# A change to a kernel

A Trainium2 kernel in raw Bass. Each change is traced through the code before it is run; then its result is given, and at the end why.

## The inputs

The reference program's inputs, by name, type and shape:

~~~text
x: float32 [8, 128, 128]
ctx_768: float32 [8, 128, 96]
mask_BxS_bf1: bool [8, 128]
mask_BxS2_bf1: bool [8, 128]
mask_BxS2_bk0: bool [8, 128]
L0_attn_Wq: float32 [128, 1024]
L0_attn_Wk: float32 [128, 1024]
L0_attn_Wv: float32 [128, 1024]
L0_attn_Wo: float32 [1024, 128]
L0_xattn_Wq: float32 [128, 512]
L0_xattn_Wk: float32 [96, 512]
L0_xattn_Wv: float32 [96, 512]
L0_xattn_Wout: float32 [512, 128]
L0_xattn_bout: float32 [128]
L0_ffn_router_w: float32 [8, 128]
L0_ffn_w1: float32 [8, 128, 512]
L0_ffn_b1: float32 [8, 512]
L0_ffn_w2: float32 [8, 512, 128]
L0_ffn_b2: float32 [8, 128]
L1_attn_Wq: float32 [16, 128, 64]
L1_attn_Wk: float32 [16, 128, 64]
L1_attn_Wv: float32 [16, 128, 64]
L1_attn_proj_w: float32 [128, 1024]
L1_attn_proj_b: float32 [128]
L1_xattn_Wq: float32 [128, 128]
L1_xattn_Wk: float32 [96, 128]
L1_xattn_Wv: float32 [96, 128]
L1_xattn_W_film_in: float32 [128, 256]
L1_xattn_b_film_in: float32 [256]
L1_xattn_W_film_out: float32 [128, 256]
L1_xattn_b_film_out: float32 [256]
L1_xattn_g_norm_in: float32 [128]
L1_xattn_b_norm_in: float32 [128]
L1_xattn_g_norm_out: float32 [128]
L1_xattn_b_norm_out: float32 [128]
L1_xattn_g_ffn: float32 [128]
L1_xattn_b_ffn: float32 [128]
L1_xattn_W1: float32 [128, 512]
L1_xattn_b1: float32 [512]
L1_xattn_W2: float32 [512, 128]
L1_xattn_b2: float32 [128]
L1_xattn_log_dt: float32 [128]
L1_xattn_A_re: float32 [128, 64]
L1_xattn_A_im: float32 [128, 64]
L1_xattn_C_re: float32 [128, 64]
L1_xattn_C_im: float32 [128, 64]
L1_xattn_D_skip: float32 [128]
L1_xattn_mod_gate: float32 []
L1_ffn_wqkv: float32 [2, 128, 1536]
L1_ffn_q_scale: float32 [2, 64]
L1_ffn_k_scale: float32 [2, 64]
L1_ffn_wo: float32 [2, 512, 128]
L1_ffn_ln_g: float32 [2, 128]
L1_ffn_ln_b: float32 [2, 128]
L1_ffn_w1: float32 [2, 128, 682]
L1_ffn_b1: float32 [2, 682]
L1_ffn_w2: float32 [2, 341, 128]
L1_ffn_b2: float32 [2, 128]
L2_attn_Wq: float32 [128, 128]
L2_attn_bq: float32 [128]
L2_attn_Wk: float32 [128, 128]
L2_attn_bk: float32 [128]
L2_attn_Wv: float32 [128, 128]
L2_attn_bv: float32 [128]
L2_attn_Wo: float32 [128, 128]
L2_attn_bo: float32 [128]
L2_attn_rel_k_emb: float32 [257, 8]
L2_attn_rel_v_emb: float32 [257, 8]
L2_xattn_Wq: float32 [128, 128]
L2_xattn_Wk: float32 [96, 128]
L2_xattn_Wv: float32 [96, 128]
L2_xattn_Wo: float32 [128, 128]
L2_ffn_gate_w: float32 [128, 8]
L2_ffn_w1: float32 [8, 128, 512]
L2_ffn_w2: float32 [8, 512, 128]
L3_attn_Wq_down: float32 [128, 1024]
L3_attn_Wk_down: float32 [128, 1024]
L3_attn_Wv_down: float32 [128, 1024]
L3_attn_Wq_up_c: float32 [64, 4]
L3_attn_Wq_up_e: float32 [64, 4]
L3_attn_Wk_up_c: float32 [64, 4]
L3_attn_Wk_up_e: float32 [64, 4]
L3_attn_Wv_up: float32 [64, 8]
L3_attn_Wc: float32 [128, 128]
L3_xattn_ln_x_g: float32 [96]
L3_xattn_ln_x_b: float32 [96]
L3_xattn_ln_l_g: float32 [128]
L3_xattn_ln_l_b: float32 [128]
L3_xattn_qn_g: float32 [64]
L3_xattn_kn_g: float32 [64]
L3_xattn_Wq: float32 [128, 128]
L3_xattn_Wkv: float32 [256, 96]
L3_xattn_Wlkv: float32 [256, 128]
L3_xattn_Wo: float32 [128, 128]
L3_xattn_bo: float32 [128]
L3_ffn_w_g: float32 [128, 8]
L3_ffn_c_fc: float32 [8, 128, 512]
L3_ffn_c_proj: float32 [8, 512, 128]
~~~

## The kernel

This version passes the check below. Parts that the changes do not touch are left out, as marked.

~~~python
# ... lines 1 to 3 stand in the diff
from concourse import mybir
LAYERS = (0, 1, 2, 3, 4, 5, 6, 7, 8, 9, 10, 11)
ALU = mybir.AluOpType
ACT = mybir.ActivationFunctionType
F32 = mybir.dt.float32
BF16 = mybir.dt.bfloat16
AX_X = mybir.AxisListType.X
ds = bass.ds
P = 128
B = 8
PAIRS = B // 2
D = 128
CTX = 96
BANK = 512
BIG = 3.0e38
FAR = 2.0 ** 100
class Marks:
    def __init__(self, sem, names, base=0):
        self.sem, self.names, self.now, self.base = sem, list(names), 0, base
        self.last_turn, self.left_out = None, []
        assert len(set(self.names)) == len(self.names)
    def leave_out(self, turn, names):
        self.last_turn, self.left_out = turn, [n for n in names if n in self.names]
    def turn(self):
        return len(self.names)
    def credit(self, eng, upto=None):
        until = len(self.names) if upto is None else self.names.index(upto)
        if until > self.now:
            if self.now:
                eng.wait_ge(self.sem, self.now)
            eng.sem_inc(self.sem, until - self.now)
        self.now = until
    def mark(self, name):
        while self.now >= 2 * len(self.names) and self.names[self.now % len(self.names)] in self.left_out:
            self.now += 1
        assert self.names[self.now % len(self.names)] == name, (self.names[self.now % len(self.names)], name)
        self.now += 1
        return 1
    def at(self, name, it=0):
        place = self.names.index(name)
        if isinstance(it, int) and it == self.last_turn:
            place -= sum(n in self.left_out for n in self.names[:place])
        return (it + 1) * len(self.names) + (self.base + place + 1)
class Core:
# ... lines 48 to 55 left out
    def marks(self, name, names):
        return Marks(self.sem(name), names)
    def count(self, name):
        if name not in self.counts:
            self.counts[name] = Count(self.sem(name))
        self.counts[name].base = self.counts[name].raised
        return self.counts[name]
    def loop_marks(self, name, names, loops):
        count = self.count(name)
# ... lines 65 to 74 left out
        self.tensor, self.at = tensor, 0
# ... lines 76 to 85 left out
def layernorm_all(core, tag, src=None, out=None, outT=None, gain=None, bias=None, width=D,
                  turn=True):
    nc = core.nc
    src = core.x if src is None else src
# ... lines 90 to 93 left out
    V = core.ln_marks("dve", ["half"] + stats(0) + stats(1) + [f"xn{b}" for b in range(B)]
                      + (["out1"] if turn else []))
    G = core.ln_marks("pool", ["rstd0", "rstd1"])
    T = core.ln_marks("pe", [f"t{b}" for b in range(B)] if turn else [])
    A = core.ln_marks("act", ["out0"] if turn else [])
# ... lines 99 to 102 left out
            nc.vector.memset(ve[:, B:], -0.5).then_inc(V.sem, V.mark("half"))
# ... lines 104 to 127 left out
        def _(pool):
            for n, half in enumerate(HALVES):
                pool.wait_ge(V.sem, V.at(f"eps{n}", -1))
                rows = slice(half[0], half[-1] + 1)
                nc.gpsimd.tensor_tensor(rstd[:, rows], ve[:, rows], ve[:, B:B + len(half)], ALU.pow) \
                    .then_inc(G.sem, G.mark(f"rstd{n}"))
        @block.tensor
        def _(pe):
            for b in range(B if turn else 0):
                pe.wait_ge(V.sem, V.at(f"xn{b}", -1))
                nc.tensor.transpose(core.ps[b // 4][0:width, (b % 4) * P:(b % 4 + 1) * P], out[:, b, 0:width],
                                    core.ident[:, :]).then_inc(T.sem, T.mark(f"t{b}"))
# ... lines 140 to 143 left out
            act.wait_ge(T.sem, T.at("t3", -1))
# ... lines 145 to 151 left out
    def __init__(self, core, c, groups, keys, V, A, G, T, banks_s, banks_t, mask=None):
        self.core, self.nc, self.groups, self.keys = core, core.nc, groups, keys
        self.V, self.A, self.G, self.T = V, A, G, T
        self.banks_s, self.banks_t, self.mask = banks_s, banks_t, mask
        self.ahead = len(banks_s)
        self.hd = BANK // keys
        self.prob = c.take(self.ahead, BANK)
        self.probT = c.take(2, BANK)
        self.masked = c.take(self.ahead, BANK) if mask is not None else None
        self.top = c.take(self.ahead, self.hd)
        self.total = c.take(self.ahead, self.hd)
        self.inv = c.take(self.ahead, self.hd)
# ... lines 164 to 170 left out
            pe.wait_ge(self.V.sem, self.before(self.V, "mask", g - self.ahead, it))
        else:
            pe.wait_ge(self.A.sem, self.before(self.A, "exp", g - self.ahead, it))
        bank = self.core.ps[self.banks_s[u]]
# ... lines 175 to 177 left out
    def pe_scores_read(self, pe, it):
        m, name = (self.V, "mask") if self.mask is not None else (self.A, "exp")
        pe.wait_ge(m.sem, m.at(f"{name}{len(self.groups) - 1}", it))
# ... lines 181 to 183 left out
        src = self.core.ps[self.banks_s[u]][:, :]
# ... lines 185 to 198 left out
        src = self.masked[:, u, :] if self.mask is not None else self.core.ps[self.banks_s[u]][:, :]
# ... lines 200 to 204 left out
    def dve_recip(self, dve, it, g):
        u = g % self.ahead
        dve.wait_ge(self.A.sem, self.A.at(f"exp{g}", it))
        dve.wait_ge(self.G.sem, self.before(self.G, "norm", g - self.ahead, it))
        self.nc.vector.reciprocal(self.inv[:, u, :], self.total[:, u, :]) \
            .then_inc(self.V.sem, self.V.mark(f"inv{g}"))
# ... lines 211 to 216 left out
    def pe_turn(self, pe, it, g):
        pe.wait_ge(self.G.sem, self.G.at(f"norm{g}", it))
        pe.wait_ge(self.V.sem, self.before(self.V, "pT", g - 2, it))
        bank = self.core.ps[self.banks_t[g % 2]]
        for j in range(BANK // P):
            mm = self.nc.tensor.transpose(bank[:, j * P:(j + 1) * P], self.prob[:, g % self.ahead, j * P:(j + 1) * P],
                                          self.core.ident[:, :])
        mm.then_inc(self.T.sem, self.T.mark(f"t{g}"))
    def dve_copy(self, dve, it, g):
        u = g % 2
        dve.wait_ge(self.T.sem, self.T.at(f"t{g}", it))
        dve.wait_ge(self.T.sem, self.before(self.T, "o", g - 2, it))
        self.nc.vector.tensor_copy(self.probT[:, u, :], self.core.ps[self.banks_t[u]][:, :]) \
            .then_inc(self.V.sem, self.V.mark(f"pT{g}"))
# ... lines 231 to 250 left out
    def run_pe(self, pe, it, before_turns=None, before_values=None):
# ... lines 252 to 279 left out
    def run_pool(self, pool, it):
        for g in range(len(self.groups)):
            self.pool_norm(pool, it, g)
def for_heads(bias, n=4):
    return bias.unsqueeze(1).broadcast_to([bias.shape[0], n, bias.shape[1]])
def names_of(groups, masked, ahead):
    probe = Softmax.__new__(Softmax)
    probe.groups, probe.mask, probe.ahead = [None] * groups, (True if masked else None), ahead
    return probe.names()
def attention_by_pairs(core, tag, c, names, heads, make, wq, wk, wv, wo, src, rows, scale,
                       bq=None, bk=None, bv=None, bo=None, key_bias=None):
    nc, ps = core.nc, core.ps
    CH = 4
    Q_BANKS, K_BANKS, V_BANKS, Y_BANKS = (4, 5), (6, 7), (0, 1), (2, 3)
    qT, kT, v = c.take(CH, 2 * P), c.take(CH, 2 * P), c.take(2, BANK)
    src2, oT = c.take(2 * P), c.take(2, BANK)
# ... lines 296 to 300 left out
    V = core.marks(f"{tag}_dve", vs + ["q0", "q1", "v1", "x0", "x1"])
    A = core.marks(f"{tag}_act", as_ + ["k0", "k1", "oT0", "oT1", "v0"])
    G = core.marks(f"{tag}_pool", gs + ["src"] + (["bias"] if key_bias is not None else []))
    T = core.marks(f"{tag}_pe", ts[:cut] + ["q0", "q1", "k0", "k1"] + ts[cut:] + ["v0", "v1", "y0", "y1"])
    for m in (V, A, G, T):
        m.leave_out(PAIRS - 1, ["q0", "q1", "k0", "k1", "v0", "v1", "src", "bias"])
    sm = make(heads(qT, kT, v), V, A, G, T, pair_bias)
    def pair(a, it):
        return a[:, ds(it * (2 * P) + 2 * P, 2 * P)]
    def turns(eng, turn):
        with eng.Fori(0, PAIRS - 1) as it:
            turn(it, True)
        turn(PAIRS - 1, False)
    with nc.Block(tag, no_gpsimd_drain=True) as block:
# ... lines 315 to 318 left out
                    pool.wait_ge(T.sem, T.at("v1", it - 1))
                nc.gpsimd.tensor_copy(src2[:rows, :], pair(src[:rows], it)).then_inc(G.sem, G.mark("src"))
# ... lines 321 to 324 left out
                        .then_inc(G.sem, G.mark("bias"))
            def turn(it, more):
                sm.run_pool(pool, it)
                if more:
                    next_pair(it)
# ... lines 330 to 343 left out
                pe.wait_ge(G.sem, G.at("src", it))
# ... lines 345 to 353 left out
                    pe.wait_ge(A.sem, A.at("v0", it - 1))
                    pe.wait_ge(V.sem, V.at("v1", it - 1))
# ... lines 356 to 361 left out
                pe.wait_ge(V.sem, V.at("q1", it - 1))
                pe.wait_ge(A.sem, A.at("k1", it - 1))
# ... lines 364 to 383 left out
        def _(act):
            def keys_out(it):
                for half in range(2):
# ... lines 387 to 390 left out
                    else:
                        for i in range(2):
                            a = nc.scalar.activation(kT[:, 2 * half + i, :],
                                                     ps[K_BANKS[half]][:, i * 2 * P:(i + 1) * 2 * P], ACT.Identity,
                                                     bias=bk[:, 2 * half + i:2 * half + i + 1])
                    a.then_inc(A.sem, A.mark(f"k{half}"))
            def values_out(it):
                act.wait_ge(T.sem, T.at("v0", it))
                nc.scalar.copy(v[:, 0, :], ps[V_BANKS[0]][:, :]).then_inc(A.sem, A.mark("v0"))
# ... lines 400 to 416 left out
        def _(dve):
# ... lines 418 to 430 left out
                dve.wait_ge(T.sem, T.at("v1", it))
                nc.vector.tensor_copy(v[:, 1, :], ps[V_BANKS[1]][:, :]).then_inc(V.sem, V.mark("v1"))
            def turn(it, more):
                if key_bias is not None:
                    dve.wait_ge(G.sem, G.at("bias", it - 1))
# ... lines 436 to 439 left out
                for u in range(2):
                    dve.wait_ge(T.sem, T.at(f"y{u}", it))
                    xr = core.x[:, ds(it * 2 + u, 1), :].rearrange("p a d -> p (a d)")
# ... lines 443 to 449 left out
def layer_l0_xattn(core, tag, w):
    ps = core.ps
    H, K = 8, 64
    CH = H * K // P
    c = Carve(core.scratch)
    wq, wk, wv = w.take(H * K), w.take(H * K), w.take(H * K)
    wo, bo = w.take(CH, D), w.take(D)
    def heads(qT, kT, v):
        groups = []
        for u in range(2):
            for par in range(2):
                rows, tok = slice(K * par, K * par + K), slice(u * P, u * P + P)
# ... lines 462 to 471 left out
def small_groups(qT, kT, v, ps, o_banks):
    groups = []
    for u in range(2):
        for j in range(4):
            part, tok = slice(32 * j, 32 * j + 8), slice(u * P, u * P + P)
            groups.append(dict(
                q=[qT[part, i, tok] for i in range(4)], k=[kT[part, i, tok] for i in range(4)],
                v=[v[:, u, (4 * i + j) * 32:(4 * i + j + 1) * 32] for i in range(4)],
                o=[ps[o_banks[u]][32 * j:32 * j + 32, i * P:(i + 1) * P] for i in range(4)]))
    return groups
# ... lines 482 to 492 stand in the diff
        self.core, self.nc = core, core.nc
        self.src, self.out = core.x if src is None else src, core.xn if out is None else out
        self.halves = 0 if earlier is None else earlier.halves + 2
        counts = [core.count(f"norm_{n}") for n in self.EVENTS] if earlier is None else earlier.counts
        self.counts = counts
        self.stats, self.aggr, self.eps, self.rstd, self.xn, self.turned = counts
    def batch(self, count, b):
        return count.at(self.halves * (B // 2) + b)
    def half(self, count, h):
        return count.at(self.halves + h)
    def dve_stats(self, dve, h):
        nc, core, half = self.nc, self.core, B // 2
        st, mv, ve = core.ln_st, core.ln_mv, core.ln_ve
        for b in range(half * h, half * h + half):
            nc.vector.bn_stats(st[:, b, :], self.src[:, b, :]).then_inc(self.stats.sem, self.stats.up())
# ... lines 508 to 514 left out
        core, half = self.core, B // 2
# ... lines 516 to 520 left out
    def dve(self, dve):
        for h in range(2):
            self.dve_stats(dve, h)
        for h in range(2):
            self.dve_xn(dve, h)
    def pool(self, pool, h):
        core, half = self.core, B // 2
        pool.wait_ge(self.eps.sem, self.half(self.eps, h))
        rows = slice(half * h, half * h + half)
        self.nc.gpsimd.tensor_tensor(core.ln_rstd[:, rows], core.ln_ve[:, rows], core.ln_half[:, rows], ALU.pow) \
            .then_inc(self.rstd.sem, self.rstd.up())
    def pe(self, pe, h, bank):
        for b in range(B // 2 * h, B // 2 * (h + 1)):
            pe.wait_ge(self.xn.sem, self.batch(self.xn, b))
            t = self.nc.tensor.transpose(self.core.ps[bank][:, b % 4 * P:(b % 4 + 1) * P], self.out[:, b, :],
                                         self.core.ident[:, :])
        t.then_inc(self.turned.sem, self.turned.up())
class SmallHeads:
    STEPS = 2 * B
    EVENTS = ("scores", "tops", "shifted", "turned", "exped", "valued", "outs", "back", "inverse", "normed",
              "turned_out", "outT", "projected", "added")
    def __init__(self, core, c, wo, more=None, o=None):
        self.core, self.nc, self.wo = core, core.nc, wo
# ... lines 544 to 546 left out
        self.qT, self.km = c.take(B * P), c.take(4, B * P)
        self.vaug = c.take(B * 16, 9).rearrange("p (b h) d -> p b h d", h=16)
        self.shift, self.top = c.take(4, BANK), c.take(4, 4)
        self.prob = self.take_prob(c)
        m = more if more is not None else c
        self.oT, self.inv, self.o2 = m.take(BANK), m.take(2, 16), m.take(2, P)
# ... lines 553 to 561 left out
    def by_head(self, ap):
        return ap.rearrange("p (h k) -> p h k", h=4)
# ... lines 564 to 567 left out
    def pe_products(self, pe, p, start, stop):
        b = p // 2
        for n in (2 * p, 2 * p + 1):
            rows = slice(32 * (n % 4), 32 * (n % 4) + 32)
# ... lines 572 to 575 left out
    def pe_masks(self, pe, p, bias):
        for n in (2 * p, 2 * p + 1):
            on, mask = bias(p // 2, n % 4)
# ... lines 579 to 670 left out
    def act_exp(self, act, p, scale):
        for n in (2 * p, 2 * p + 1):
            act.wait_ge(self.turned.sem, self.turned.at(n))
            self.nc.scalar.activation(self.prob_of(n), self.by_head(self.core.ps[4 + n % 2][:, :]), ACT.Exp, scale=scale) \
                .then_inc(self.exped.sem, self.exped.up())
# ... lines 676 to 690 left out
    nc, ps, norm = core.nc, core.ps, NormInBlock(core)
    c = Carve(core.scratch)
    wq, wk, wv, wo, of_four = w.take(P), w.take(P), w.take(P), w.take(D), w.take(4)
    sm = SmallHeads(core, c, wo)
    keys = c.take(BANK)
    ones_set, keys_made, values_made, keys_out, keys_read, keys_out1, values_out, x_out, queries_made, queries_out = (
        core.count(n) for n in ("ones_set", "keys_made", "values_made", "keys_out", "keys_read",
                                                "keys_out1", "values_out", "x_out", "queries_made", "queries_out"))
    half = lambda h: slice(h * BANK, h * BANK + BANK)
# ... lines 700 to 770 left out
    nc, ps, norm = core.nc, core.ps, NormInBlock(core)
# ... lines 772 to 775 left out
    sm = SmallHeads(core, c, wc)
# ... lines 777 to 779 left out
    (ones_set, eff_made, eff_out, x_out, made, rotated, k_summed, q_summed, keys_out, values_made, values_out) = (
        core.count(n) for n in ("ones_set", "eff_made", "eff_out", "x_out", "made", "rotated",
                                                "k_summed", "q_summed", "keys_out", "values_made", "values_out"))
    half = lambda h: slice(h * BANK, h * BANK + BANK)
# ... lines 784 to 878 left out
        self.eng, self.chain, self.n = eng, chain, 0
# ... lines 880 to 886 left out
def mixture(core, tag, c, w1, w2, act_func, gates, b1=None, aside=None):
    nc, ps, x = core.nc, core.ps, core.x
# ... lines 889 to 893 left out
    V = core.loop_marks("mixture_dve", ["gate"] + [f"acc{n}" for n in range(U)], E // 2)
    A = core.loop_marks("mixture_act", (["bias"] if b1 is not None else []) + [f"h{n}" for n in range(U * HC)], E // 2)
    T = core.loop_marks("mixture_pe", [m for n in range(U) for m in [f"u{n * HC + i}" for i in range(HC)]
                                 + ([f"y{n - 1}"] if n else [])] + [f"y{U - 1}"], E // 2)
# ... lines 898 to 900 left out
        def _(sp):
            with sp.Fori(0, E // 2) as it:
                for s in range(2):
                    sp.wait_ge(T.sem, T.at(f"y{2 * s + 1}", it - 1))
                    sp.dma_start(wa[s], w1[ds(it * 2 + s, 1)].rearrange("e p f -> p (e f)")).then_inc(loads[s].sem, 16)
                    sp.dma_start(wb[s].rearrange("p c d -> p (c d)"),
                                 w2[ds(it * 2 + s, 1)].rearrange("e p f -> p (e f)")).then_inc(loads[s].sem, 16)
        @block.gpsimd
        def _(pool):
            if aside is not None:
                aside(pool)
# ... lines 912 to 1016 left out
        def _(pe):
            pe_logits(core, pe, tag, wr, logits_done)
        @block.scalar
        def _(act):
            act.wait_ge(shifted.sem, shifted.at(0))
            nc.scalar.activation(prob, prob, ACT.Exp).then_inc(exp_done.sem, exp_done.up())
# ... lines 1023 to 1057 left out
        def _(act):
            act.wait_ge(shifted.sem, shifted.at(0))
            nc.scalar.activation(prob, prob, ACT.Exp).then_inc(exp_done.sem, exp_done.up())
# ... lines 1061 to 1125 left out
        def _(act):
            act.wait_ge(shifted.sem, shifted.at(0))
            nc.scalar.activation(prob, prob, ACT.Exp).then_inc(exp_done.sem, exp_done.up())
# ... lines 1129 to 1153 left out
def layer_l0_attn(core, tag, w):
    nc, ps = core.nc, core.ps
    CH = 8
# ... lines 1157 to 1174 left out
    def bank(u, n):
        return ps[4 * u + n]
    with nc.Block(tag, no_gpsimd_drain=True) as block:
# ... lines 1178 to 1262 left out
        def _(dve):
            dve.sem_inc(V.sem, V.turn())
            dve.wait_ge(zeroed, 1)
            with dve.Fori(0, PAIRS) as it:
                for u in range(2):
                    dve.wait_ge(T.sem, T.at(f"k{u}", it))
                    for half, m in enumerate(("maxA", "maxB")):
                        nc.vector.tensor_reduce(top[:, u, 4 * half:4 * half + 4],
                                                bank(u, half)[:, :].rearrange("p (a b) -> p a b", a=4), AX_X,
                                                ALU.max, negate=True).then_inc(V.sem, V.mark(f"{m}{u}"))
                for u in range(2):
                    dve.wait_ge(A.sem, A.at(f"exp{u}", it))
                    nc.vector.reciprocal(inv[:, u, :], tot[:, u, :]).then_inc(V.sem, V.mark(f"inv{u}"))
                    dve.wait_ge(T.sem, T.at(f"t{u}", it))
                    nc.vector.tensor_copy(ekT[u][:, 0:BANK], bank(u, 2)[:, :]).then_inc(V.sem, V.mark(f"tA{u}"))
# ... lines 1278 to 1292 left out
                for u in range(2):
                    nc.vector.tensor_tensor(gg[u][:, 4:8, :], bank(u, 1)[:, :].rearrange("p (a b) -> p a b", a=4),
                                            inv[:, u, 4:8].unsqueeze(2).broadcast_to([P, 4, P]),
# ... lines 1296 to 1298 left out
                    nc.vector.tensor_copy(mm_[u], bank(u, 2)[:, 0:P]).then_inc(V.sem, V.mark(f"m{u}"))
                for u in range(2):
                    dve.wait_ge(T.sem, T.at(f"y{u}", it))
# ... lines 1302 to 1472 stand in the diff
    c = Carve(core.scratch)
    wqk, wvl = w.take(2 * P), w.take(P)
    wkc, wvc = w.take(P), w.take(P)
# ... lines 1476 to 1482 left out
    qT, kT, v = c.take(2, P), c.take(2, 2 * P), c.take(2, 2 * P)
    oT = c.take(2, P)
# ... lines 1485 to 1488 left out
    G = core.marks(f"{tag}_pool", ["copies", "root0", "root1"] + gs)
    T = core.marks(f"{tag}_pe", ["p0", "p1", "v", "tq0", "tq1"] + ts + ["y0", "y1"])
    groups = []
# ... lines 1492 to 1498 left out
    with nc.Block(f"{tag}_weights", no_gpsimd_drain=True) as block:
        @block.scalar
        def _(act):
            act.wait_ge(*core.w_loaded[tag])
        @block.vector
        def _(dve):
            dve.wait_ge(*core.w_loaded[tag])
# ... lines 1506 to 1856 left out
        def _(act):
            if outT is not None:
                act.wait_ge(s_pe.sem, s_pe.at(4))
                nc.scalar.copy(outT[:, 0:BANK], ps[1][:, :]).then_inc(s_act.sem, s_act.up())
def local_attention(core, tag, c, res, wqkv, wo, tables):
    nc, ps = core.nc, core.ps
    H, K = 8, 64
    A_BANKS, T_BANKS, QK_BANKS, O_BANKS = (0, 1), (2, 3), (4, 5), (6, 7)
# ... lines 1865 to 1904 left out
            def project(u, n):
                nc.tensor.matmul(ps[QK_BANKS[n]][:, :], core.xnT[:, u * P:(u + 1) * P],
                                 wqkv[:, n * BANK:(n + 1) * BANK], start=True, stop=True) \
                    .then_inc(qk_made.sem, qk_made.up())
# ... lines 1909 to 2078 left out
        def _(act):
            for n in range(2 * N):
                i, m = n % N, widths[n % N]
                act.wait_ge(pe_up.sem, pe_up.at(n))
                if n >= 2:
                    act.wait_ge(dve_gate.sem, dve_gate.at(n - 2))
                nc.scalar.activation(gl[0:m, n % 2, :], ps[2 * (n % 2) + 1][0:m, :], ACT.Gelu, bias=bg[0:m, i:i + 1]) \
                    .then_inc(act_gelu.sem, act_gelu.up())
# ... lines 2087 to 2098 left out
def layer_l1_ffn(core, tag, w):
    nc = core.nc
    DEPTH, HID, K = 2, 341, 64
# ... lines 2102 to 2117 left out
                def _(pe):
                    pe.wait_ge(*core.w_loaded[tag])
                @block.vector
                def _(dve):
                    dve.wait_ge(*core.w_loaded[tag])
# ... lines 2123 to 2135 left out
        def _(dve):
            nc.vector.tensor_tensor(core.x[:, :, :], core.x[:, :, :], res, ALU.add).then_inc(added, 1)
# ... lines 2138 to 2235 left out
def top_attention(core, tag, c, spare, toe, wq, wk, wv, film, film_bias, gate, g_in, b_in, u, scale_out, shift_out):
    nc, ps, norm = core.nc, core.ps, NormInBlock(core)
    H, K, TOP = 4, 32, 32
# ... lines 2239 to 2260 left out
    with nc.Block(tag, no_gpsimd_drain=True) as block:
        @block.sync
        def _(sp):
            sp.dma_start(core.conv_dram.ap(), core.conv_kp).then_inc(taps.sem, 16)
            sp.wait_ge(taps.sem, taps.base + 16)
            CHN = 16
# ... lines 2267 to 2477 left out
def state_space_out(core, tag, c, toe, u, scale_out, shift_out, w1, w2, b1, b2, gf, bf, g_out, b_out):
# ... lines 2479 to 2492 left out
    with nc.Block(tag, no_gpsimd_drain=True) as block:
# ... lines 2494 to 2563 left out
        def _(dve):
# ... lines 2565 to 2579 left out
            for h in range(2):
                dve.wait_ge(down.sem, down.at(h))
                dve.wait_ge(biased.sem, biased.at(h))
                part = u[:, in_half(h), :].rearrange("p b d -> p (b d)")
# ... lines 2584 to 2587 left out
                part = core.xn[:, in_half(h), :]
# ... lines 2589 to 2592 left out
                nc.vector.tensor_tensor(core.x[:, in_half(h), :], core.x[:, in_half(h), :], part, ALU.add) \
                    .then_inc(added.sem, added.up())
def layer_l1_xattn(core, tag, w):
    c = Carve(core.scratch)
    wq, wk, wv = w.take(P), w.take(P), w.take(P)
# ... lines 2598 to 2606 left out
def wide(*parts):
    out = []
    for a in parts:
        a = np.asarray(a)
        a = a.reshape(a.shape[0], -1)
        out.append(np.pad(a, ((0, P - a.shape[0]), (0, 0))))
    return np.ascontiguousarray(np.concatenate(out, 1))
def rows(a):
    a = np.asarray(a)
    return a.reshape(-1, P, a.shape[-1]).transpose(1, 0, 2).reshape(P, -1)
def lay_weights(i):
    g = {k: np.asarray(v) for k, v in i.items()}
    lay = {}
    lay["l0_xattn"] = wide(g["L0_xattn_Wq"], g["L0_xattn_Wk"], g["L0_xattn_Wv"],
                           rows(g["L0_xattn_Wout"]), g["L0_xattn_bout"][None])
    of_four = (np.arange(P)[:, None] % 32 // 8 == np.arange(4)[None, :]).astype(np.float32)
    lay["l2_xattn"] = wide(*[g[f"L2_xattn_W{n}"] for n in "qkvo"], of_four)
    lay["l2_ffn"] = wide(g["L2_ffn_gate_w"])
    tri = np.triu(np.ones((P, P), np.float32))
    lay["l3_ffn"] = wide(g["L3_ffn_w_g"], tri)
# ... lines 2627 to 2637 stand in the diff
                           *[g[f"L3_xattn_ln_{n}"][:, None] for n in ("x_g", "x_b", "l_g", "l_b")],
                           twice(g["L3_xattn_qn_g"]), twice(g["L3_xattn_kn_g"]))
    parts = [*xpos_tables(), np.eye(P, k=1, dtype=np.float32)]
    swapped = lambda a: np.concatenate([a[32:], a[:32]])
    every = lambda a: np.broadcast_to(a[None], (P, a.shape[0]))
# ... lines 2643 to 2680 left out
FLT_MAX = float(np.finfo(np.float32).max)
def rope_tables():
    inv = 1.0 / 10000.0 ** (np.arange(0, 4, 2, dtype=np.float32) / 4)
# ... lines 2684 to 2690 left out
def xpos_tables():
# ... lines 2692 to 2694 left out
    scale = ((half + 0.4 * 64) / (1.4 * 64))[None, :] ** ((t - P // 2) / 32.0)[:, None]
    cos, sin = np.tile(np.cos(fr), 2), np.concatenate([-np.sin(fr), np.sin(fr)], -1)
    scale = np.tile(scale, 2)
# ... lines 2698 to 2702 left out
def build(nc, x_in, ctx_in, ctxk_in, masks_in, text_in, ssm_in, out, weights, experts):
    names = [LAYER_NAMES[n] for n in LAYERS]
    with ExitStack() as ctx:
# ... lines 2706 to 2728 left out
        core.ident_bf, core.causal_bf = core.sbuf("ident_bf", [P, P], BF16), core.sbuf("causal_bf", [P, P], BF16)
        core.band_bf = core.sbuf("band_bf", [P, P], BF16)
        core.ones_bf, core.key_bias = core.sbuf("ones_bf", [P, P], BF16), core.sbuf("key_bias", [P, B * P], BF16)
        core.ps = [ctx.enter_context(nc.psum_tensor(f"bank{n}", [P, BANK], F32)) for n in range(8)]
# ... lines 2733 to 2738 stand in the diff
            name = names[n]
            width = weights[name].shape[1]
            eng.dma_start(wbuf[n % 2][:, 0:width], weights[name]).then_inc(buffer_loaded[n % 2], 16)
        with nc.Block("start", no_gpsimd_drain=True) as block:
            @block.sync
            def _(sp):
                sp.dma_start(core.ssm.inputs, ssm_in).then_inc(core.ssm.loaded, 16)
                sp.dma_start(core.x[:, :, :], x_in.rearrange("b s d -> s b d")).then_inc(loaded, 16)
                sp.dma_start(core.ctxT[:CTX, :], ctx_in).then_inc(loaded, 16)
                sp.dma_start(mask_b[:, :], masks_in.broadcast_to([P, 2 * B * P])).then_inc(loaded, 16)
                sp.dma_start(text_b[:, :], text_in).then_inc(loaded, 16)
                load_weights(sp, 0)
                sp.dma_start(core.ctxk[:, :, :], ctxk_in.rearrange("b s d -> s b d")).then_inc(loaded, 16)
                sp.wait_ge(loaded, 80)
            @block.scalar
            def _(act):
                conv_angles_act(core, act)
            @block.vector
            def _(dve):
                conv_angles_dve(core, dve)
                dve.wait_ge(loaded, 80)
# ... lines 2760 to 2765 left out
            def _(pool):
                nc.gpsimd.memset(core.ln_half[:, :], -0.5)
                nc.gpsimd.memset(core.ones_bf[:, :], 1.0)
                nc.gpsimd.memset(core.ident_bf[:, :], 0.0).then_inc(constants, 1)
                nc.gpsimd.memset(core.causal_bf[:, :], 0.0).then_inc(constants, 1)
# ... lines 2771 to 2793 left out
                    def _(sp):
                        load_weights(sp, n + 1)
# ... lines 2796 to 2801 left out
            def _(sp):
                sp.dma_start(out.rearrange("b s d -> s b d"), core.x[:, :, :]).then_inc(stored, 16)
                sp.wait_ge(stored, 16)
# ... lines 2805 to 2809 left out
def kernel(**inputs):
# ... lines 2811 to 2821 left out
    lay = lay_weights(g)
# ... lines 2823 to 2835 left out
~~~

## The check

Each version is built for the chip and then run in the instruction-level simulator with its race detector on. The run must end, and the outputs must be finite and agree with the reference within bounds. A version can fail by a data race, a semaphore race, a deadlock, NaN or inf, wrong values, a read of memory that it has not written, or a refusal by the build. The simulator fills memory that was never written with NaN and refuses most reads of bytes that still belong to an earlier tile.

## Change 1, to the kernel above

~~~diff
--- before.py
+++ after.py
@@ -1,3 +1,4 @@
+import itertools
 from contextlib import ExitStack
 import numpy as np
 import concourse.bass as bass
@@ -482,11 +483,11 @@
 class Count:
     def __init__(self, sem):
         self.sem, self.raised, self.base = sem, 0, 0
-    def up(self):
-        self.raised += 1
-        return 1
-    def at(self, n):
-        return self.base + n + 1
+    def up(self, by=1):
+        self.raised += by
+        return by
+    def at(self, n, by=1):
+        return self.base + (n + 1) * by
 class NormInBlock:
     EVENTS = ("stats", "aggr", "eps", "rstd", "xn", "turned")
     def __init__(self, core, src=None, out=None, earlier=None):
@@ -1302,171 +1303,232 @@
                     xr = core.x[:, ds(it * 2 + u, 1), :].rearrange("p a d -> p (a d)")
                     nc.vector.tensor_tensor(xr, xr, bank(u, 3)[:, 0:D], ALU.add).then_inc(V.sem, V.mark(f"x{u}"))
 def layer_l1_attn(core, tag, w):
-    nc, ps = core.nc, core.ps
-    H, K, TG = 16, 64, 8
-    SEQ = P // TG
+    nc, ps, norm = core.nc, core.ps, NormInBlock(core)
+    H, K, UNITS, STEPS = 16, 64, B // 2, 2 * B
+    S_BANKS, T_BANKS, F_BANKS, O_BANKS = (0, 1), (2, 3), (4, 5), (6, 7)
     c = Carve(core.scratch)
     wq, wk, wv = w.take(H * K), w.take(H * K), w.take(H * K)
-    wp, bp, bias = w.take(H, D), w.take(D), w.take(P)
-    q, k, vT = (c.take(SEQ, H, TG)[0:K] for _ in range(3))
-    v = c.take(SEQ, K)
-    oT = c.take(H, P)[0:K]
-    groups = [dict(q=[q[:, 4 * g + i].rearrange("p a b -> p (a b)") for i in range(4)],
-                   k=[k[:, 4 * g + i].rearrange("p a b -> p (a b)") for i in range(4)],
-                   v=[v[:, 4 * g + i, :] for i in range(4)],
-                   o=[ps[2 + g % 2][0:K, i * P:(i + 1) * P] for i in range(4)]) for g in range(4)]
-    CHUNKS = [(n, half) for half in range(2) for n in "qkv"]
-    dsts, wts = dict(q=q, k=k, v=vT), dict(q=wq, k=wk, v=wv)
-    S_BANKS, T_BANKS, O_BANKS, Y_BANK = (6, 7, 4, 5), (0, 1), (2, 3), 2
-    V = core.marks(f"{tag}_dve", [f"{n}{g}" for g in range(4) for n in ("mask", "max")]
-                   + ["inv0", "inv1", "pT0", "inv2", "pT1", "odd_q0", "inv3", "pT2", "odd_k0", "pT3",
-                      "odd_v0", "odd_q1", "odd_k1", "odd_v1", "x"])
-    A = core.marks(f"{tag}_act", ["exp0", "v0", "exp1", "v1", "exp2", "exp3", "even_q0", "even_k0", "oT0", "even_v0",
-                                  "oT1", "even_q1", "even_k1", "even_v1", "oT2", "oT3"])
-    G = core.marks(f"{tag}_pool", [f"norm{g}" for g in range(4)])
-    T = core.marks(f"{tag}_pe", ["s0", "s1", "s2", "s3", "vt0", "vt1", "q0", "k0", "v0", "q1", "t0", "t1", "o0", "t2",
-                                 "o1", "k1", "t3", "o2", "v1", "o3", "y"])
-    T.leave_out(B - 1, [f"{n}{half}" for n, half in CHUNKS])
-    for m, part in ((V, "odd"), (A, "even")):
-        m.leave_out(B - 1, [f"{part}_{n}{half}" for n, half in CHUNKS])
-    sm = Softmax(core, c, groups, P, V, A, G, T, S_BANKS, T_BANKS, mask=lambda g: for_heads(bias))
-    layernorm_all(core, tag)
-    def halves(dst, half, par):
-        return dst[:, :, 8 * half + par:8 * half + 8:2, :].rearrange("p s c t -> p c s t")
-    def source(m, par):
-        return ps[S_BANKS[m % 4]][64 * par:64 * par + 64, :].rearrange("p (c s t) -> p c s t", c=4, t=TG)
-    def turns(eng, turn):
-        with eng.Fori(0, B - 1) as it:
-            turn(it, True)
-        turn(B - 1, False)
+    wp, bp = w.take(H, D), w.take(1)
+    qT, kT = (c.take(2 * 16, P).rearrange("p (r s) t -> p r s t", r=2) for _ in range(2))
+    vtok = c.take(2, H * K)
+    vaug = c.take(4 * 16, K + 1).rearrange("p (r s) d -> p r s d", r=4)
+    shift, prob = c.take(2, BANK), c.take(8, P)
+    top, inv = c.take(2, 4), c.take(2, 4)
+    o, oT = c.take(2 * 4, P).rearrange("p (r j) d -> p r j d", r=2), c.take(H, P)
+    yT, y = c.take(2, P), c.take(2, D)
+    by_head = lambda ap: ap.rearrange("p (h k) -> p h k", k=P)
+    tokens = lambda ap: ap.rearrange("p (b t) -> p b t", b=2)
+    rows = lambda n: slice(K * n, K * n + K)
+    half = lambda h: slice(h * BANK, h * BANK + BANK)
+    (ones_set, x_out, filled, emptied, stored, loaded0, loaded1, scores, tops, shifted, turned, exped, valued, inverse,
+     normed, added) = (
+        core.count(n) for n in (
+            "ones_set", "x_out", "bank_filled", "bank_emptied", "v_stored", "v_loaded0", "v_loaded1",
+            "attn_scores", "attn_tops", "attn_shifted", "attn_turned", "attn_exped", "attn_valued", "attn_inverse",
+            "attn_normed", "attn_added"))
+    loaded = (loaded0, loaded1)
+    TURNS = range(-5, STEPS + 2)
+    PER_TURN = 3
+    def projections(n):
+        return [((n + 5) // 4, PER_TURN * ((n + 5) % 4) + j) for j in range(PER_TURN)] if n + 5 < 4 * UNITS else []
+    def finished(n):
+        return (n - 5) // 4 if n >= 5 and n % 4 == 1 else None
+    order = []
+    for n in TURNS:
+        order += [] if finished(n) is None else [("yT", finished(n), i) for i in range(2)]
+        order += [("in", u, m) for u, m in projections(n)] + ([("o", n - 1)] if 0 <= n - 1 < STEPS else [])
+        order += [] if finished(n) is None else [("y", finished(n))]
+    place = {name: f for f, name in enumerate(order)}
     with nc.Block(tag, no_gpsimd_drain=True) as block:
+        @block.sync
+        def _(sp):
+            for b in range(B):
+                sp.wait_ge(emptied.sem, emptied.at(place["in", b // 2, b % 2 * 2 + 1]))
+                if b >= 2:
+                    sp.wait_ge(loaded[b % 2].sem, loaded[b % 2].at(b // 2 - 1, 16))
+                sp.dma_start(core.v_dram.ap()[b % 2], vtok[:, b % 2, :]).then_inc(stored.sem, stored.up(16))
+                sp.wait_ge(stored.sem, stored.at(b, 16))
+                if b == 0:
+                    sp.wait_ge(ones_set.sem, ones_set.at(0))
+                if b >= 4:
+                    sp.wait_ge(valued.sem, valued.at(4 * (b - 4) + 3))
+                src = bass.AP(tensor=core.v_dram.ap().tensor, offset=b % 2 * P * H * K,
+                              ap=[[K, P], [8 * H * K, 16], [1, K]])
+                sp.dma_start(vaug[:, b % 4, :, 0:K], src).then_inc(loaded[b % 2].sem, loaded[b % 2].up(16))
         @block.gpsimd
         def _(pool):
-            G.credit(pool)
-            turns(pool, lambda it, more: sm.run_pool(pool, it))
+            nc.gpsimd.memset(vaug[:, :, :, K:K + 1], 1.0).then_inc(ones_set.sem, ones_set.up())
+            for h in range(2):
+                norm.pool(pool, h)
+            for u in range(UNITS):
+                pool.wait_ge(emptied.sem, emptied.at(place["y", u]))
+                xs = core.x[:, 2 * u:2 * u + 2, :]
+                nc.gpsimd.tensor_tensor(xs, xs, y, ALU.add).then_inc(added.sem, added.up())
         @block.tensor
         def _(pe):
-            def project(it, m):
-                n, half = CHUNKS[m]
-                if m >= 4:
-                    pe.wait_ge(V.sem, V.at("odd_{}{}".format(*CHUNKS[m - 4]), it))
-                for i in range(4):
-                    ch = 4 * half + i
-                    mm = nc.tensor.matmul(ps[S_BANKS[m % 4]][:, i * P:(i + 1) * P], wts[n][:, ch * P:(ch + 1) * P],
-                                          core.xnT[:, ds(it * P + P, P)], start=True, stop=True)
-                mm.then_inc(T.sem, T.mark(f"{n}{half}"))
-            def turn(it, more):
-                pe.wait_ge(V.sem, V.at("odd_v1", it - 1))
-                pe.wait_ge(A.sem, A.at("even_v1", it - 1))
-                for g in range(4):
-                    sm.pe_scores(pe, it, g)
-                for half in range(2):
-                    for s in range(8):
-                        mm = nc.tensor.transpose(ps[T_BANKS[half]][:, s * K:(s + 1) * K],
-                                                 vT[:, 8 * half + s].rearrange("p a b -> p (a b)"),
-                                                 core.ident[0:K, 0:K])
-                    mm.then_inc(T.sem, T.mark(f"vt{half}"))
-                if more:
-                    sm.pe_scores_read(pe, it)
-                    for m in range(4):
-                        project(it, m)
-                pe.wait_ge(A.sem, A.at("v1", it))
-                sm.pe_turn(pe, it, 0)
-                sm.pe_turn(pe, it, 1)
-                pe.wait_ge(V.sem, V.at("x", it - 1))
-                sm.pe_values(pe, it, 0)
-                sm.pe_turn(pe, it, 2)
-                sm.pe_values(pe, it, 1)
-                if more:
-                    project(it, 4)
-                sm.pe_turn(pe, it, 3)
-                pe.wait_ge(A.sem, A.at("oT0", it))
-                sm.pe_values(pe, it, 2)
-                if more:
-                    project(it, 5)
-                pe.wait_ge(A.sem, A.at("oT1", it))
-                sm.pe_values(pe, it, 3)
-                pe.wait_ge(A.sem, A.at("oT3", it))
-                for h in range(H):
-                    nc.tensor.matmul(ps[Y_BANK][:, 0:D], oT[:, h, :], wp[0:K, h, :], start=(h == 0), stop=False)
-                nc.tensor.matmul(ps[Y_BANK][:, 0:D], core.ones[0:1, 0:P], bp[0:1, :], start=False, stop=True) \
-                    .then_inc(T.sem, T.mark("y"))
+            fills = itertools.count()
+            def bank():
+                f = next(fills)
+                if f >= 2:
+                    pe.wait_ge(emptied.sem, emptied.at(f - 2))
+                return ps[F_BANKS[f % 2]]
+            def project(u, m):
+                out = bank()
+                if m < 4:
+                    b = 2 * u + m // 2
+                    t = nc.tensor.matmul(out[:, :], core.xnT[:, b * P:(b + 1) * P], wv[:, m % 2 * BANK:m % 2 * BANK + BANK],
+                                         start=True, stop=True)
+                else:
+                    weight, first = (wq, 4 * (m - 4)) if m < 8 else (wk, 4 * (m - 8))
+                    for i in range(4):
+                        for n in range(2):
+                            t = nc.tensor.matmul(
+                                tokens(out[rows(n), i * P:(i + 1) * P]), weight[:, (first + i) * K:(first + i + 1) * K],
+                                tokens(core.xnT[:, 2 * u * P:2 * u * P + 2 * P])[:, :, rows(n)], start=True, stop=True)
+                t.then_inc(filled.sem, filled.up())
             pe.wait_ge(*core.w_loaded[tag])
-            for m, (n, half) in enumerate(CHUNKS):
-                T.credit(pe, f"{n}{half}")
-                project(-1, m)
-            T.credit(pe)
-            turns(pe, turn)
+            norm.pe(pe, 0, O_BANKS[0])
+            pe.wait_ge(x_out.sem, x_out.at(0))
+            for n in TURNS:
+                if 0 <= n < STEPS:
+                    for i in range(2):
+                        pe.wait_ge(shifted.sem, shifted.at(2 * n + i))
+                        if n > 0:
+                            pe.wait_ge(exped.sem, exped.at(2 * (n - 1) + i))
+                        for j in range(4):
+                            t = nc.tensor.transpose(ps[T_BANKS[i]][:, j * P:(j + 1) * P],
+                                                    shift[:, i, j * P:(j + 1) * P], core.ident[:, :])
+                        t.then_inc(turned.sem, turned.up())
+                if 0 <= n + 1 < STEPS:
+                    u, first = (n + 1) // 4, (n + 1) % 4 * 4
+                    if first == 0:
+                        pe.wait_ge(emptied.sem, emptied.at(place["in", u, 11]))
+                    for i in range(2):
+                        nc.tensor.matmul(by_head(ps[S_BANKS[i]][:, :]), core.ident_bf[:, :],
+                                         for_heads(core.causal_bf[:, :]), start=True, stop=False)
+                    for j in range(4):
+                        for i in range(2):
+                            t = nc.tensor.matmul(ps[S_BANKS[i]][:, j * P:(j + 1) * P], qT[rows(i), u % 2, first + j, :],
+                                                 kT[rows(i), u % 2, first + j, :], start=False, stop=(j == 3))
+                            if j == 3:
+                                t.then_inc(scores.sem, scores.up())
+                if finished(n) is not None:
+                    pe.wait_ge(emptied.sem, emptied.at(place["o", 4 * finished(n) + 3]))
+                    outs = [bank(), bank()]
+                    for h in range(H):
+                        for i in range(2):
+                            t = nc.tensor.matmul(outs[i][:, 0:P], wp[rows(i), h, :], oT[rows(i), h, :],
+                                                 start=(h == 0), stop=(h == H - 1))
+                            if h == H - 1:
+                                t.then_inc(filled.sem, filled.up())
+                for u, m in projections(n):
+                    if u == 2 and m == 0:
+                        pe.wait_ge(x_out.sem, x_out.at(1))
+                    project(u, m)
+                if n == -5:
+                    norm.pe(pe, 1, O_BANKS[1])
+                if 0 <= n < STEPS:
+                    b = n // 2
+                    if n == 0:
+                        pe.wait_ge(x_out.sem, x_out.at(1))
+                    if n % 2 == 0:
+                        pe.wait_ge(loaded[b % 2].sem, loaded[b % 2].at(b // 2, 16))
+                    for i in range(2):
+                        if n > 0:
+                            pe.wait_ge(normed.sem, normed.at(2 * (n - 1) + i))
+                        pe.wait_ge(exped.sem, exped.at(2 * n + i))
+                        for j in range(4):
+                            t = nc.tensor.matmul(ps[O_BANKS[i]][:, j * (K + 1):(j + 1) * (K + 1)], prob[:, 4 * i + j, :],
+                                                 vaug[:, b % 4, 8 * i + n % 2 * 4 + j, :], start=True, stop=True)
+                        t.then_inc(valued.sem, valued.up())
+                if 0 <= n - 1 < STEPS:
+                    pe.wait_ge(normed.sem, normed.at(2 * (n - 1) + 1))
+                    out = bank()
+                    for j in range(4):
+                        t = nc.tensor.transpose(out[:, j * P:(j + 1) * P], o[:, (n - 1) % 2, j, :], core.ident[:, :])
+                    t.then_inc(filled.sem, filled.up())
+                if finished(n) is not None:
+                    pe.wait_ge(emptied.sem, emptied.at(place["yT", finished(n), 1]))
+                    out = bank()
+                    for i in range(2):
+                        t = nc.tensor.transpose(out[:, i * P:(i + 1) * P], yT[:, i, :], core.ident[:, :])
+                    t.then_inc(filled.sem, filled.up())
         @block.scalar
         def _(act):
-            def even(it, m):
-                n, half = CHUNKS[m]
-                act.wait_ge(T.sem, T.at(f"{n}{half}", it))
-                nc.scalar.mul(halves(dsts[n], half, 0), source(m, 0), K ** -0.5 if n == "q" else 1.0) \
-                    .then_inc(A.sem, A.mark(f"even_{n}{half}"))
-            def out(it, g):
-                act.wait_ge(T.sem, T.at(f"o{g}", it))
-                nc.scalar.copy(oT.rearrange("p h (s t) -> p s h t", t=TG)[:, 4 * g:4 * g + 4],
-                               ps[O_BANKS[g % 2]][0:K, :].rearrange("p (s h t) -> p s h t", s=4, t=TG)) \
-                    .then_inc(A.sem, A.mark(f"oT{g}"))
-            def turn(it, more):
-                for g in range(4):
-                    sm.act_exp(act, it, g)
-                    if g < 2:
-                        act.wait_ge(T.sem, T.at(f"vt{g}", it))
-                        nc.scalar.copy(v[:, 8 * g:8 * g + 8, :].rearrange("p a b -> p (a b)"),
-                                       ps[T_BANKS[g]][:, :]).then_inc(A.sem, A.mark(f"v{g}"))
-                if more:
-                    even(it, 0)
-                    even(it, 1)
-                out(it, 0)
-                if more:
-                    even(it, 2)
-                out(it, 1)
-                if more:
-                    for m in (3, 4, 5):
-                        even(it, m)
-                out(it, 2)
-                out(it, 3)
-            for m, (n, half) in enumerate(CHUNKS):
-                A.credit(act, f"even_{n}{half}")
-                even(-1, m)
-            A.credit(act)
+            fills = itertools.count()
+            def bank():
+                f = next(fills)
+                act.wait_ge(filled.sem, filled.at(f))
+                return ps[F_BANKS[f % 2]]
+            def empty(u, m):
+                src = bank()
+                if m < 4:
+                    b = 2 * u + m // 2
+                    if b >= 2 and m % 2 == 0:
+                        act.wait_ge(stored.sem, stored.at(b - 2, 16))
+                    a = nc.scalar.copy(vtok[:, b % 2, m % 2 * BANK:m % 2 * BANK + BANK], src[:, :])
+                else:
+                    dst, first, scale = (qT, 4 * (m - 4), K ** -0.5) if m < 8 else (kT, 4 * (m - 8), 1.0)
+                    a = nc.scalar.mul(
+                        dst[:, u % 2, :, :].rearrange("p s (t i) -> p s t i", i=H)[:, :, :, first:first + 4],
+                        src[:, :].rearrange("p (i s t) -> p s t i", i=4, t=8), scale)
+                a.then_inc(emptied.sem, emptied.up())
             core.load_table(ACT.Exp)
-            turns(act, turn)
+            act.wait_ge(*core.w_loaded[tag])
+            act.wait_ge(norm.turned.sem, norm.half(norm.turned, 0))
+            nc.scalar.copy(core.xnT[:, half(0)], ps[O_BANKS[0]][:, :]).then_inc(x_out.sem, x_out.up())
+            for n in TURNS:
+                if 0 <= n < STEPS:
+                    for i in range(2):
+                        act.wait_ge(turned.sem, turned.at(2 * n + i))
+                        nc.scalar.activation(prob[:, 4 * i:4 * i + 4, :], by_head(ps[T_BANKS[i]][:, :]), ACT.Exp) \
+                            .then_inc(exped.sem, exped.up())
+                if finished(n) is not None:
+                    for i in range(2):
+                        nc.scalar.activation(yT[:, :, rows(i)], tokens(bank()[:, 0:P]), ACT.Identity, bias=bp) \
+                            .then_inc(emptied.sem, emptied.up())
+                for u, m in projections(n):
+                    empty(u, m)
+                if 0 <= n - 1 < STEPS:
+                    at = ((n - 1) // 2 % 2 * 8 + (n - 1) % 2 * 4) * 8
+                    nc.scalar.copy(oT[:, :, at:at + 32].rearrange("p i (j t) -> p i j t", t=8),
+                                   bank()[:, :].rearrange("p (j t i) -> p i j t", j=4, t=8)) \
+                        .then_inc(emptied.sem, emptied.up())
+                if finished(n) is not None:
+                    src = bank()
+                    if finished(n) > 0:
+                        act.wait_ge(added.sem, added.at(finished(n) - 1))
+                    nc.scalar.copy(y.rearrange("p b d -> p (b d)"), src[:, 0:2 * D]).then_inc(emptied.sem, emptied.up())
         @block.vector
         def _(dve):
-            def odd(it, m):
-                n, half = CHUNKS[m]
-                dve.wait_ge(A.sem, A.at(f"even_{n}{half}", it))
-                nc.vector.tensor_scalar(halves(dsts[n], half, 1), source(m, 1), K ** -0.5 if n == "q" else 1.0, None,
-                                        ALU.mult).then_inc(V.sem, V.mark(f"odd_{n}{half}"))
-            def turn(it, more):
-                for g in range(4):
-                    sm.dve_max(dve, it, g)
-                sm.dve_recip(dve, it, 0)
-                sm.dve_recip(dve, it, 1)
-                sm.dve_copy(dve, it, 0)
-                sm.dve_recip(dve, it, 2)
-                sm.dve_copy(dve, it, 1)
-                if more:
-                    odd(it, 0)
-                sm.dve_recip(dve, it, 3)
-                sm.dve_copy(dve, it, 2)
-                if more:
-                    odd(it, 1)
-                sm.dve_copy(dve, it, 3)
-                if more:
-                    for m in (2, 3, 4, 5):
-                        odd(it, m)
-                dve.wait_ge(T.sem, T.at("y", it))
-                xr = core.x[:, ds(it, 1), :].rearrange("p a d -> p (a d)")
-                nc.vector.tensor_tensor(xr, xr, ps[Y_BANK][:, 0:D], ALU.add).then_inc(V.sem, V.mark("x"))
-            for m, (n, half) in enumerate(CHUNKS):
-                V.credit(dve, f"odd_{n}{half}")
-                odd(-1, m)
-            V.credit(dve)
-            turns(dve, turn)
+            norm.dve(dve)
+            dve.wait_ge(norm.turned.sem, norm.half(norm.turned, 1))
+            dve.wait_ge(x_out.sem, x_out.at(0))
+            nc.vector.tensor_copy(core.xnT[:, half(1)], ps[O_BANKS[1]][:, :]).then_inc(x_out.sem, x_out.up())
+            for n in range(-1, STEPS):
+                if n + 1 < STEPS:
+                    for i in range(2):
+                        dve.wait_ge(scores.sem, scores.at(2 * (n + 1) + i))
+                        nc.vector.tensor_reduce(top[:, i, :], by_head(ps[S_BANKS[i]][:, :]), AX_X, ALU.max, negate=True) \
+                            .then_inc(tops.sem, tops.up())
+                    for i in range(2):
+                        dve.wait_ge(tops.sem, tops.at(2 * (n + 1) + i))
+                        nc.vector.tensor_tensor(by_head(shift[:, i, :]), by_head(ps[S_BANKS[i]][:, :]),
+                                                top[:, i, :].unsqueeze(2).broadcast_to([P, 4, P]), ALU.add) \
+                            .then_inc(shifted.sem, shifted.up())
+                if n >= 0:
+                    for i in range(2):
+                        dve.wait_ge(valued.sem, valued.at(2 * n + i))
+                        out = ps[O_BANKS[i]][:, 0:4 * (K + 1)].rearrange("p (h k) -> p h k", k=K + 1)
+                        nc.vector.reciprocal(inv[:, i, :], out[:, :, K]).then_inc(inverse.sem, inverse.up())
+                    if n >= 2:
+                        dve.wait_ge(filled.sem, filled.at(place["o", n - 2]))
+                    for i in range(2):
+                        dve.wait_ge(inverse.sem, inverse.at(2 * n + i))
+                        out = ps[O_BANKS[i]][:, 0:4 * (K + 1)].rearrange("p (h k) -> p h k", k=K + 1)
+                        nc.vector.tensor_tensor(o[:, n % 2, :, rows(i)], out[:, :, 0:K],
+                                                inv[:, i, :].unsqueeze(2).broadcast_to([P, 4, K]), ALU.mult) \
+                            .then_inc(normed.sem, normed.up())
 def layer_l3_xattn(core, tag, w):
     nc, ps = core.nc, core.ps
     H, K = 2, 64
@@ -2627,11 +2689,9 @@
     lay["l0_ffn"] = wide(g["L0_ffn_router_w"].T, g["L0_ffn_b1"].reshape(8, 4, P).transpose(2, 0, 1), g["L0_ffn_b2"])
     lay["l0_attn"] = wide(g["L0_attn_Wq"], g["L0_attn_Wk"], rows(g["L0_attn_Wv"].T), rows(g["L0_attn_Wo"]))
     heads = lambda a: a.transpose(1, 0, 2).reshape(D, 16 * 64)
-    pos = np.arange(P) % 8 * 16 + np.arange(P) // 8
-    interleaved = np.where(pos[:, None] >= pos[None, :], 0.0, -FLT_MAX).astype(np.float32)
-    lay["l1_attn"] = wide(*[heads(g[f"L1_attn_W{n}"]) for n in "qkv"],
-                          g["L1_attn_proj_w"].T.reshape(16, 64, D).transpose(1, 0, 2),
-                          g["L1_attn_proj_b"][None], interleaved)
+    proj = g["L1_attn_proj_w"].T.reshape(16, 64, D).transpose(1, 0, 2)
+    lay["l1_attn"] = wide(*[heads(g[f"L1_attn_W{n}"]) for n in "qkv"], np.concatenate([proj, proj]),
+                          g["L1_attn_proj_b"][:, None])
     twice = lambda a: np.concatenate([a, a])[:, None]
     lkv = g["L3_xattn_Wlkv"].T
     lay["l3_xattn"] = wide(g["L3_xattn_Wq"].T, lkv, g["L3_xattn_Wkv"].T, g["L3_xattn_Wo"].T, g["L3_xattn_bo"][None],
@@ -2733,6 +2793,7 @@
         buffer_loaded = [core.sem(f"weights{n}_loaded") for n in range(2)]
         core.w_loaded = {name: (buffer_loaded[n % 2], 16 * (n // 2 + 1)) for n, name in enumerate(names)}
         core.conv_dram = nc.dram_tensor("conv_kernels", (P, 2 * P), F32, kind="Internal")
+        core.v_dram = nc.dram_tensor("values", (2, P, 16 * 64), F32, kind="Internal")
         loaded, prepared, stored = core.sem("inputs_loaded"), core.sem("constants_ready"), core.sem("out_stored")
         constants = core.sem("bf_constants_cleared")
         def load_weights(eng, n):
~~~

### Trace

1. The hunks.
- Import of `itertools`.
- `Count.up` and `Count.at` take `by`; default 1.
- `layer_l1_attn` is rewritten and unrolled: `NormInBlock`, banks S (0,1), T (2,3), F (4,5), O (6,7), buffers qT, kT, vtok, vaug, shift, prob, top, inv, o, oT, yT, y, sixteen counts, a DRAM round trip for v.
- `lay["l1_attn"]`: `proj` doubled to 128 rows, bias as a column, mask dropped.
- `core.v_dram` of shape (2, 128, 1024).

2. Space. Old carve in fp32 columns: 3×2048 + 1024 + 2048, plus Softmax 2048+1024+2048+48 = 14384. New: 8192 + 2048 + 4160 + 1024 + 1024 + 16 + 1024 + 2048 + 256 + 256 = 20048 columns, 80192 bytes. The size of `core.scratch` and the semaphore total are left out. Weights shrink: 3072+2048+1 = 5121 on both sides.

3. `x_out`: who raises it? The wait sites are PE `x_out.at(0)`, PE `x_out.at(1)` and DVE `x_out.at(0)`. ACT raises it once (half 0). DVE raises it once, after `dve.wait_ge(x_out.sem, x_out.at(0))`, so value 1 is ACT's and value 2 is DVE's. `projections`: n=-5..-2 give u=0, n=-1..2 u=1, n=3..6 u=2, n=7..10 u=3. u=1 reads batches 2 and 3, in half 0; u=2 waits `at(1)`. Unambiguous.

4. Fill order. PE per turn: two yT banks, projections, o, y. ACT has the same order, as does `order`. `bank()` waits `emptied.at(f-2)`, ACT waits `filled.at(f)`. `finished` gives 0..3 at n=5, 9, 13, 17, and TURNS ends at 17. The wait on `place["o", 4u+3]`: o3 is filled at turn 4, o15 at turn 16, both earlier. With `outs = [bank(), bank()]` both waits name earlier fills. No cycle on F.

5. Are score banks overwritten before DVE has read them? At turn n, PE waits `shifted.at(2n+i)` for both i before writing the scores of step n+1. Turn -1 is the first use. `shift[:, i]` for step n+1 is written after `scores.at(2(n+1)+i)`, which follows the transposes of step n; the Trainium skill, TensorE page, states matmuls finish in program order. T banks wait `exped.at(2(n-1)+i)`. `prob` of step n follows `turned` n, which follows the value matmuls of n-1. All ordered.

6. Accumulation in S: the mask matmul has `start=True` over the whole bank, setting the written bits; q·k with `start=False` adds. `stop=(j == 3)` lands once per bank. i=0 uses rows 0..63 into bank 0, i=1 rows 64..127 into bank 1, so different row tiles use different banks. The same holds for `outs[i]`. The value matmuls each start and stop on disjoint 65-column ranges, total 260 ≤ 512, and nothing accumulates afterwards.

7. O banks. Bank 6 is read by ACT for xnT, bank 7 by DVE; the values at n=0 wait `x_out.at(1)`, which covers both. Later steps wait `normed.at(2(n-1)+i)`. `inv[:, i]` at step n against the multiply at n-1: `valued` n needs PE's wait on `normed` n-1. `top` at n+1: `scores` follows PE's wait on `shifted` n. `o[:, n%2]` waits `filled.at(place["o", n-2])`. Each closes on a printed wait.

8. qT/kT slot u%2. ACT writes slot 0 for u=2 at m=4, turn 4. Readers of slot 0 are the scores of steps 0..3, issued at turns -1..2, before that fill on PE, so `filled` orders them. Readers of u wait `place["in", u, 11]`: u=1 fills m=11 at turn 2, scores of step 4 are at turn 3; u=3 at turn 10, step 12 at turn 11. For oT: turn 5 reads o0..o3 in the yT matmuls; ACT's o4 write waits a later fill. Clean.

9. The SP path. The store of b waits `place["in", b//2, b%2*2+1]`. ACT's overwrite of vtok waits `stored.at(b-2, 16)` at even m, and odd m follows on the same engine. Only one store is in flight, since SP waits `stored.at(b, 16)`. The DRAM slot is reused after `loaded[b%2].at(b//2-1, 16)`, which also keeps one load per semaphore. vaug slot b%4 waits `valued.at(4(b-4)+3)`: batch b' uses steps 2b' and 2b'+1, whose last index is 4b'+3. The ones column reaches PE through SP's wait on `ones_set` and `loaded0`.

10. Deadlock there? ACT at turn 3 (b=4) needs stored 2; SP passes b=1 freely, b=2 needs an emptied fill of turn -1. ACT at turn 4 (m=3, b=5 odd m) has no wait; b=5 with m=2 at turn 3 needs stored 3, free of `valued`. ACT at turn 7, b=6 needs stored 4; b=7 needs stored 5, behind the load of 4, which needs `valued.at(3)` from turn 1. Load 7 needs `valued.at(15)`, turn 7, and is consumed at turn 14. No cycle.

11. Bounds of the gather: 127×64 + 15×8192 + 63 = 131071, the last element of one slot of 128×1024. Partition p = 8t+h... with step 64 and 16 heads per token, p = t×16 + h for t in 0..7, group s = tokens 8s..8s+7.

12. Values. In `project`, `out[rows(n)]` holds, for both batches b, tokens 64n..64n+63: columns (b, 64 tokens). The ACT view is (i, s=16, t=8), so s = 8b + local group, and partition half n covers groups 8n+local. dst column is t×16+h, matching step 11. Step n: u = n//4, first = n%4×4, so batch 2u + (n%4)//2 = n//2, local group n%2×4+j. The vaug index `8*i + n%2*4 + j` matches. The old mask ordered column h×8+t by position t×16+h, causal; the new layout is already in that order, so a plain causal mask fits. The contents of `causal_bf` are set in left-out lines. Scores have q on partitions, and are transposed so keys lie on partitions for `prob`. `o[:, r, j, rows(i)]` transposes to partitions (i, d), columns (j, t, h); oT column is b×64 + local×8 + t. `outs[i]` gives [D, (b, 64)], written to `yT[:, :, rows(i)]` with bias per partition, then transposed per batch. Consistent.

13. Tail. yT rewrite at turn 9 follows later fills than the y transposes of turn 5. `y` waits `added.at(u-1)`. Pool's write of x follows `emptied`, far downstream of the norm's reads. ACT waits `w_loaded` for `bp`. GpSimd touches only SBUF. The q/k matmuls write two column tiles of one bank with row tile equal; allowed.

14. Weighing. No fault follows from the printed lines. The riskiest access is the reload of `vaug[:, b % 4]`, closed by `sp.wait_ge(valued.sem, valued.at(4 * (b - 4) + 3))`. Residual risk lies in unprinted lines: scratch size against 20048 columns, semaphore count, and the orientation of `causal_bf`. The forecast is a pass.

Verdict before the run: it passes the check (chance of passing: 62 in 100).

### Result

The version failed with a data race.

~~~text
RaceCondition: Single-core race (core 0)
READ(x_res) without proper synchronization with prior op WRITE(x_res) which is Pool instruction #233, but this READ is only synchronized with Pool instructions through #232.
Prior Instruction I-2371 :  PL TensorTensor wait:S[bank_emptied]>=76 out=[dt.float32@x_res_set+768:[[1024, 128], [1, 256]]] in=[dt.float32@x_res_set+768:[[1024, 128], [1, 256]], dt.float32@scratch_set+19792:[[25088, 128], [1, 256]]] op=AluOpType.add  update:S[attn_added]++1
Current Instruction I-4631 : DVE BNStats out=[dt.float32@ln_st_set+36:[[48, 128], [1, 6]]] in=[dt.float32@x_res_set+768:[[1024, 128], [1, 128]]]  update:S[norm_stats]++1
~~~

## Trying a fix

The prior line is Pool's add for u=3: `x_res` columns 768 to 1023 are batches 6 and 7, and `order` holds 8 yT, 48 in, 16 o and 4 y fills, so `place["y", 3]` is 75 and its wait is 76. The current line is a later DVE `bn_stats` of batch 6. ACT waits `added.at(finished(n) - 1)` before rewriting `y`, so the last such wait is `added.at(2)`, which covers #232. Nothing waits for #233, and the block is built with `no_gpsimd_drain=True`. The change moved the add from DVE to Pool without this exit wait; step 13 looked only at the earlier norm's reads. Some engine can wait `added.at(UNITS - 1)` before leaving. DVE suits, being the reader. The other printed Pool writes here already have waiters.

~~~diff
--- before.py
+++ after.py
@@ -1530,4 +1530,5 @@
                                                 inv[:, i, :].unsqueeze(2).broadcast_to([P, 4, K]), ALU.mult) \
                             .then_inc(normed.sem, normed.up())
+            dve.wait_ge(added.sem, added.at(UNITS - 1))
 def layer_l3_xattn(core, tag, w):
     nc, ps = core.nc, core.ps
~~~

The wait counts all four additions, so DVE cannot reach the next layer's `bn_stats` before Pool has written batches 6 and 7. It stands after DVE's last multiply, and Pool's last add needs only ACT's final fill, which needs nothing later from DVE, so no cycle arises. No space or semaphore is added. The remaining risk is a second fault in the later layers or in values, since the race stopped the run before the outputs were compared. Chance of passing: 86 in 100.

The patched version passed the check.

The run confirms that waiting for the fourth add cures the race; it was not run on a chip. The code that ends a block is not printed. That it leaves Pool's last write unawaited is read from the option's name and from the report, which finds the read synchronised only through #232. "ACT's final fill" is wrong: PE fills, ACT empties. "already have waiters" is partly a guess, since the wait on Pool's `rstd` write lies in left-out lines.

## Why change 1 failed

The Trainium skill's page "Trainium Architecture — The Big Picture" gives the deciding rule: engines run in parallel and synchronise only through semaphores. Before the change, the add into x ran on DVE, the engine that also runs the later `bn_stats`, and `no_gpsimd_drain` does not name DVE. A chip is exposed too: if DVE arrives first, the statistics of batches 6 and 7 can come from x without the attention output (not run).

The trace in hindsight. Step 13 went wrong: "Pool's write of x follows `emptied`, far downstream of the norm's reads." It checked what precedes the write and never asked who reads x afterwards. No step noted that the residual add had moved from `nc.vector` to `nc.gpsimd`, or asked whether the end of a block opened with `no_gpsimd_drain=True` completes Pool's work.

Step 14 therefore ranked the `vaug` reload as riskiest. Its sentence "No fault follows from the printed lines" is false: the four increments of `added`, the three waits on it and the block's option are all printed.

Step 2's 20048 columns hold on recount, and so does the fill order of step 4. The fragment "p = 8t+h" in step 11 is false; the p = t×16 + h that follows is right. The patched version's pass showed no second fault.

To carry over. When a change moves a block's output write onto GpSimd in a block opened with `no_gpsimd_drain=True`, count the increments of its semaphore against the waits. Check that the last write is awaited before another engine touches those bytes, at the end of this block or in a later one.
